# A change to a kernel

A Trainium2 kernel in Tile. Each change is traced through the code before it is run; then its result is given, and at the end why.

## The inputs

The reference program's inputs, by name, type and shape:

~~~text
L0_attn_x: float32 [16, 256, 128]
L0_attn_Wq: float32 [128, 128]
L0_attn_bq: float32 [128]
L0_attn_Wk: float32 [128, 32]
L0_attn_bk: float32 [32]
L0_attn_Wv: float32 [128, 32]
L0_attn_bv: float32 [32]
L0_attn_Wo: float32 [128, 128]
L0_attn_bo: float32 [128]
L0_attn_g1: float32 [128]
L0_attn_b1: float32 [128]
L0_attn_Wf1: float32 [128, 512]
L0_attn_bf1: float32 [512]
L0_attn_Wf2: float32 [512, 128]
L0_attn_bf2: float32 [128]
L0_attn_g2: float32 [128]
L0_attn_b2: float32 [128]
L0_ffn_gate_w: float32 [8, 128]
L0_ffn_w1: float32 [8, 448, 128]
L0_ffn_w2: float32 [8, 128, 448]
L0_ffn_w3: float32 [8, 448, 128]
~~~

## The kernel

This version passes the check below. Parts that the changes do not touch are left out, as marked.

~~~python
from contextlib import ExitStack
import numpy as np
import concourse.bass as bass
import concourse.tile as tile
from concourse import mybir
from concourse._compat import with_exitstack
from concourse.bass import ts
from concourse.masks import make_identity
F32 = mybir.dt.float32
BF16 = mybir.dt.bfloat16
F16 = mybir.dt.float16
I32 = mybir.dt.int32
AF = mybir.ActivationFunctionType
ALU = mybir.AluOpType
AX = mybir.AxisListType
B, T, D = 16, 256, 128
H, KVH, HD = 16, 4, 8
GRP = H // KVH
WIN = 32
DFF = 512
E, F = 8, 448
EPS = 1e-5
JITTER2 = 0.02
NEG = -(2.0**100)
BELOW_ALL = -3e38
P = 128
R = 2
NB = B // R
BT = R * T // P
RQ = 4
NQ = B // RQ
QB = RQ // R
NU = 2
UT = NB // NU * BT
SB = T // WIN
GD = KVH * HD
KEYS = 2 * WIN
NFC = 4
FT = F - 3 * P
NDF = DFF // P
NTOK = B * T
TT = NTOK // P
TOP = 2
NSLOT = TOP * TT + E - 1
SG = 4
NW_BUF = 3
WCH = 4
ROW = D + 2
WEXP = 2 * F + NFC * D
WQ, WK, WKS, WV = 0, 256, 288, 320
NW = 352
COLS = ["g1", "b1", "g2", "b2"]
def _packs(*groups):
    out = []
    for g in groups:
        parts, c0 = {}, 0
        for name, *shape in g:
            parts[name] = (c0, shape)
            c0 += int(np.prod(shape))
        out.append({"parts": parts, "width": c0})
    return out
PACKS = _packs(
# ... lines 63 to 71 left out
def attn_moe_kernel(ctx: ExitStack, tc: tile.TileContext, a: dict, out: bass.AP):
    nc = tc.nc
    const = ctx.enter_context(tc.tile_pool(name="const", bufs=1))
    sb = ctx.enter_context(tc.tile_pool(name="sb", bufs=2))
    sm = ctx.enter_context(tc.tile_pool(name="sm", bufs=3))
    dram = ctx.enter_context(tc.tile_pool(name="dram", bufs=1, space=bass.MemoryType.DRAM))
    pa = ctx.enter_context(tc.tile_pool(name="pa", bufs=5, space=bass.MemoryType.PSUM))
    ph = ctx.enter_context(tc.tile_pool(name="ph", bufs=2, space=bass.MemoryType.PSUM))
    py = ctx.enter_context(tc.tile_pool(name="py", bufs=1, space=bass.MemoryType.PSUM))
    def bc(ap, axis, n):
        shape = list(ap.shape)
        shape.insert(axis, n)
        return ap.unsqueeze(axis).to_broadcast(shape)
    def bank(name):
        return pa.tile([P, 512], F32, tag="pa", name=name)
    def quarter(r):
        return slice(32 * r, 32 * r + 32)
# ... lines 89 to 91 left out
    def pack(k, where, tag=None):
        t = where.tile(
            [P, PACKS[k]["width"]], F32, tag=tag or f"pack{k}", name=f"pack{k}", bufs=1
        )
        nc.sync.dma_start(t, a[f"pack{k}"])
        for name, (c0, shape) in PACKS[k]["parts"].items():
            v = t[:, c0 : c0 + int(np.prod(shape))]
            if len(shape) == 2:
                v = v.rearrange("p (a b) -> p a b", b=shape[1])
            packs[name] = v
    xs = [sb.tile([P, BT, D], F32, tag="x", name=f"x_{n}", bufs=NB) for n in range(NB)]
# ... lines 103 to 109 left out
    gate, cols, first, lower = (packs[k] for k in ("gate", "cols", "first", "lower"))
    tile_start, keep, spare = (packs[k] for k in ("tile_start", "keep", "spare"))
    numbers = packs["numbers"]
    wall, cosk, sink = (packs[k] for k in ("wall", "cosk", "sink"))
# ... lines 114 to 116 left out
    ident = const.tile([P, P], F32, tag="ident", name="ident")
    make_identity(nc, ident)
    ones = const.tile([P, P], F32, tag="ones", name="ones")
    nc.vector.memset(ones, 1.0)
    eps = const.tile([P, 2], F32, tag="eps", name="eps")
    nc.vector.memset(eps[:, 0:1], EPS)
    nc.vector.memset(eps[:, 1:2], EPS * EPS)
    power = const.tile([P, QB * BT], F32, tag="power", name="power")
    nc.vector.memset(power, -0.5)
    def col(name):
        k = COLS.index(name)
        return cols[:, k : k + 1]
    table = dram.tile([NTOK, ROW], F32, tag="table", name="table")
# ... lines 130 to 132 left out
    def after(i, last, why):
        tc.add_manual_dep(
            i.ins, last.ins.name,
            mybir.DependencyInfo(mybir.DependencyClass.Sync, mybir.DependencyReason.DATA),
            reason=why,
        )
    def add(*some):
        for i in some:
            for last in adds[-1]:
                after(i, last, "they may share rows")
        adds.append(some)
    def stats(src, n, name):
        st = sm.tile([P, n, 6], F32, tag=f"ln_st{n}", name=f"st_{name}", bufs=1)
        mv = sm.tile([P, n, 2], F32, tag=f"ln_mv{n}", name=f"mv_{name}")
        for t in range(n):
            nc.vector.bn_stats(st[:, t, :], src(t))
        for t in range(n):
            nc.vector.bn_aggr(mv[:, t, :], st[:, t, :])
        return mv
    def small(n, tag, name):
        return sm.tile([P, n], F32, tag=f"ln_{tag}{n}", name=f"{tag}_{name}")
    sg = const.tile([P, TT], F32, tag="sg", name="sg")
    counts = const.tile([P, NU, E], F32, tag="counts", name="counts")
    hots = const.tile([P, TOP, TT, E], F32, tag="hots", name="hots")
    places = const.tile([P, TT, E], F32, tag="places", name="places")
    number_of = const.tile([P, TT], F16, tag="number_of", name="number_of")
# ... lines 159 to 161 left out
    def tokens(n):
        return lambda t: xs[n][:, t, :]
    def moments(u):
        n = UT
        st = sm.tile([P, n, 6], F32, tag="st_all", name=f"st_{u}", bufs=2)
# ... lines 167 to 170 left out
        m2 = sm.tile([P, n], F32, tag="m2", name=f"m2_{u}", bufs=2)
        dv = sm.tile([P, 2, n], F32, tag="dv", name=f"dv_{u}", bufs=2)
# ... lines 173 to 177 left out
        roots = sm.tile([P, 2, n], F32, tag="roots", name=f"roots_{u}", bufs=2)
# ... lines 179 to 182 left out
        r = const.tile([P, 2, n], F32, tag=f"r{u}", name=f"r_{u}")
        nc.vector.reciprocal(r, roots)
        sh = const.tile([P, 2, n], F32, tag=f"sh{u}", name=f"sh_{u}")
# ... lines 186 to 188 left out
        nc.vector.tensor_tensor(sg[:, ts(u, n)], roots[:, 1], r[:, 0], ALU.mult)
    def norm_on(eng, dst, src, scale, shift):
        if eng is nc.scalar:
            nc.scalar.activation(dst, src, AF.Identity, bias=shift, scale=scale)
        else:
            eng.tensor_scalar(dst, src, scale, shift, ALU.mult, ALU.add)
    def rows_in(u, some, eng):
        r, sh = norm[u]
        if u not in xns:
            xns[u] = sb.tile([P, UT, ROW], F32, tag="xn", name=f"xn_{u}", bufs=NU)
        for t in some:
            norm_on(
                eng, xns[u][:, t, 0:D], xs[(u * UT + t) // BT][:, t % BT, :],
                r[:, 0, t : t + 1], sh[:, 0, t : t + 1],
            )
    def turn(n, engines):
        u, k = divmod(n, NB // NU)
        r, sh = norm[u]
        rows = sb.tile([P, BT, D], F32, tag="rows", name=f"rows_n{n}", bufs=4)
# ... lines 208 to 216 left out
        nT[n] = sb.tile([P, BT * P], F32, tag="nT", name=f"nT_{n}", bufs=NB)
# ... lines 218 to 222 left out
    def by_token(u):
        g = sb.tile([P, BT * P], F32, tag="gT", name=f"g_{u}", bufs=5)
        nc.scalar.copy(g, routed[u])
        pg = ph.tile([P, BT, NB // NU, 32], F32, tag="ph", name=f"pg_{u}")
        for t in range(BT):
            nc.tensor.transpose(pg[:, t].rearrange("p k e -> p (k e)"), g[:, ts(t, P)], ident)
        routed[u] = pg
    def tmp(shape, tag, name, dt=F32):
        return sm.tile([P, *shape], dt, tag=f"r_{tag}", name=f"{tag}_{name}", bufs=NU)
    def route(u):
        pg = routed.pop(u)
        s, dif, ex, fac = (
            v[:, k] for v in (
                sb.tile([P, 2, TOP, UT, E], F32, tag="pT", name=f"{name}_{u}", bufs=8)
# ... lines 237 to 239 left out
        few = sb.tile([P, 4, UT * E], F32, tag="pT", name=f"few_{u}", bufs=8)
# ... lines 241 to 272 left out
        pp = ph.tile([P, 2, E * UT], F32, tag="ph", name=f"pplace_{u}")
# ... lines 274 to 296 left out
        big = sb.tile([P, TOP, UT, E], F32, tag="rope", name=f"big_{u}", bufs=3)
# ... lines 298 to 309 left out
        at = const.tile([P, 2, TOP, UT], F16, tag=f"at{u}", name=f"at_{u}")
# ... lines 311 to 335 left out
    own = const.tile([P, NSLOT], I32, tag="own", name="own")
    fresh = const.tile([P, NSLOT], I32, tag="fresh", name="fresh")
    first_of = const.tile([P, NSLOT], F32, tag="first_of", name="first_of")
    token = const.tile([P, NSLOT], I32, tag="token", name="token")
    row = const.tile([P, NSLOT], I32, tag="row", name="row")
    lane = {}
    ramp = sb.tile([P, P, UT], F16, tag="kb", name="ramp", bufs=1)
    def in_lanes(u):
        for c in range(TOP):
            tag = (("qb", "vb"), ("oT", "x2"))[u][c]
            lane[u, c] = v = sb.tile([P, P, UT], F16, tag=tag, name=f"lane_{u}_{c}", bufs=1)
            nc.vector.tensor_tensor(v, ramp, bc(found_at[u][:, 1, c], 1, P), ALU.is_equal)
    def slots():
# ... lines 349 to 364 left out
        for u in range(NU):
            big = sb.tile([P, TOP, UT, E], F32, tag="rope", name=f"base_{u}", bufs=3)
# ... lines 367 to 376 left out
        found = py.tile([P, TOP, NSLOT], F32, tag="py", name="found")
        for c in range(TOP):
            for u in range(NU):
                v = sb.tile([P, NSLOT, UT], F16, tag="gT", name=f"tile_{u}_{c}", bufs=5)
# ... lines 381 to 391 left out
        past = sb.tile([P, NSLOT, E], F32, tag="gT", name="past", bufs=5)
# ... lines 393 to 400 left out
    def tokens_of(found):
        sum_f = tmp([NSLOT], "sum_f", 0)
        nc.vector.tensor_copy(sum_f, found[:, 1])
        nc.vector.tensor_tensor(sum_f, found[:, 0], sum_f, ALU.add)
        nc.vector.scalar_tensor_tensor(token, sum_f, 0.0, sum_f, ALU.is_gt, ALU.subtract)
        nc.vector.tensor_scalar(token, token, NTOK - 1, None, ALU.bitwise_and)
        empty = tmp([NSLOT], "empty", 0)
        nc.vector.scalar_tensor_tensor(empty, sum_f, 0.0, spare, ALU.is_equal, ALU.mult)
        nc.vector.tensor_tensor(row, token, empty, ALU.add)
        nc.vector.tensor_scalar(first_of, found[:, 0], 0.0, None, ALU.not_equal)
    def number(src, high, why):
        return nc.values_load(
            src, engines=[mybir.EngineType.SP], min_val=0, max_val=high,
            skip_runtime_bounds_check_because=why,
        )
    class Experts:
        def __init__(self):
            self.group, self.w, self.xT, self.th, self.it, self.ready = {}, {}, {}, {}, {}, []
            self.p, self.wt = {}, {}
            self.its = [
                const.tile([P, NFC, P], F32, tag=f"it{k}", name=f"it_{k}") for k in range(2)
            ]
            self.ws = [
                const.tile([P, WEXP], F32, tag=f"wexp{k}", name=f"w_{k}") for k in range(NW_BUF)
            ]
            for it in self.its:
                nc.vector.memset(it[FT:P, 3], 0.0)
        def fetch(self, j):
# ... lines 429 to 431 left out
            if c == 0:
                self.group[g] = sb.tile([P, SG, ROW], F32, tag="slx", name=f"slx_{g}", bufs=3)
# ... lines 434 to 441 left out
        def notes(self, g):
            s = self.group[g]
            n = min(SG, NSLOT - g * SG)
            wt = sm.tile([P, SG], F32, tag="wt", name=f"wt_{g}")
            nc.vector.tensor_tensor(
                wt[:, 0:n], first_of[:, g * SG : g * SG + n], s[:, 0:n, D + 1], ALU.mult
            )
            nc.vector.tensor_tensor(wt[:, 0:n], wt[:, 0:n], s[:, 0:n, D], ALU.add)
            self.wt[g] = wt
# ... lines 451 to 463 left out
        def rows(self, j):
            self.px = py.tile([P, P], F32, tag="py", name=f"pxs_{j}")
            nc.tensor.transpose(self.px, self.group[j // SG][:, j % SG, 0:D], ident)
        def rows_copy(self, j):
            self.xT[j] = xT = sb.tile([P, P], F32, tag="slxT", name=f"slxT_{j}", bufs=3)
            nc.scalar.copy(xT, self.px)
        def chunks(self, name):
            return ph.tile([P, NFC, P], F32, tag="ph", name=name)
        def up(self, j, k):
            n = NFC - k
            if k == 0:
                self.p[j, 0] = self.chunks(f"p_{j}")
            for c in range(n):
                nc.tensor.matmul(
                    self.p[j, k][:, c, :], lhsT=self.w[j][:, ts(NFC * k + c, P)], rhs=self.xT[j],
                    start=True, stop=True,
                )
        def gate(self, j):
            p = self.p.pop((j, 0))
            self.th[j] = th = sb.tile([P, NFC, P], F32, tag="th", name=f"th_{j}")
            nc.scalar.activation(th, p, AF.Tanh, scale=0.5)
            nc.vector.scalar_tensor_tensor(th, th, 1.0, p, ALU.add, ALU.mult)
            self.it[j] = it = self.its[j % len(self.its)]
            nc.vector.tensor_tensor(it[0:FT, 3], p[FT:P, 3], th[0:FT, 3], ALU.mult)
        def gated(self, j):
            nc.vector.tensor_tensor(
                self.it[j][:, 0:3], self.p.pop((j, 1))[:, 0:3], self.th.pop(j)[:, 0:3], ALU.mult
            )
        def down(self, j):
            self.p[j + 1, 1] = p = self.chunks(f"y_{j}")
            if j < 0:
                return
            w, it = self.w.pop(j), self.it.pop(j)
            for c in range(NFC):
                nc.tensor.matmul(
                    p[:, 3], lhsT=it[:, c, :], rhs=w[:, 2 * F + c * D : 2 * F + (c + 1) * D],
                    start=(c == 0), stop=(c == NFC - 1),
                )
        def scaled(self, j):
            if j < 0:
                return
            y = sb.tile([P, D], F32, tag="sly", name=f"sly_{j}", bufs=7)
            c0 = j % SG
            nc.scalar.mul(y, self.p[j + 1, 1][:, 3], self.wt[j // SG][:, c0 : c0 + 1])
            self.ready.append((j, y))
        def send(self):
            if not self.ready:
# ... lines 511 to 521 left out
        def begin(self):
            self.fetched = []
            self.weights(0)
            for j in range(2 * SG):
                self.fetch(j)
            for j in range(1, NW_BUF):
                self.weights(j)
        def first_half(self, j):
            self.fetch(j + 2 * SG)
            self.send()
            self.up(j, 0)
            if j + 2 < NSLOT:
                self.rows(j + 2)
        def after_first(self, j):
            self.gate(j)
            if j + 2 < NSLOT:
                self.rows_copy(j + 2)
            if j % SG == 0 and j > 0:
                self.notes(j // SG)
        def second_half(self, j):
            self.down(j - 1)
            self.up(j, 1)
            if 0 < j and j - 1 + NW_BUF < NSLOT:
                self.weights(j - 1 + NW_BUF)
        def after_second(self, j):
            self.scaled(j - 1)
            self.gated(j)
    wallg = const.tile([P, NW], F32, tag="wallg", name="wallg")
    bias = const.tile([P, 11], F32, tag="bias", name="bias")
    bo2 = const.tile([P, D], F32, tag="bo2", name="bo2")
    wf1g = const.tile([P, DFF], F32, tag="wf1g", name="wf1g")
    bf1g = const.tile([P, NDF], F32, tag="bf1g", name="bf1g")
    ohb = const.tile([P, P], BF16, tag="ohb", name="ohb")
    mkb = const.tile([P, 6 * P], BF16, tag="mkb", name="mkb")
    def fold():
        nc.vector.tensor_scalar(wallg, wall, col("g1"), None, ALU.mult)
        nc.vector.tensor_copy(ohb, packs["oh"])
        nc.vector.tensor_copy(mkb, packs["mk"])
        yield
        pb = bank("pbias")
        for k in range(10):
            for r in range(RQ):
# ... lines 564 to 570 left out
        yield
        nc.vector.tensor_tensor(bias[:, 0:10], pb[:, 0:10], qbias[:, 0:10], ALU.add)
        nc.vector.tensor_tensor(bias[0:GD, 10:11], pb[0:GD, 10:11], qbias[0:GD, 10:11], ALU.add)
        yield
        bvr = sb.tile([GD, P], F32, tag="hT", name="bvr", bufs=1)
        nc.vector.tensor_scalar(bvr, ones[0:GD, :], bias[0:GD, 10:11], None, ALU.mult)
        nc.vector.tensor_scalar(wf1g, wf1, col("g2"), None, ALU.mult)
        yield
        po = bank("pbo")
        for j in range(GRP):
            nc.tensor.matmul(
                po[:, 0:D], lhsT=bvr, rhs=wo[0:GD, j, :], start=(j == 0), stop=(j == GRP - 1)
            )
        pf = bank("pbf")
        for c in range(NDF):
            nc.tensor.matmul(
                pf[:, c : c + 1], lhsT=wf1[:, ts(c, P)], rhs=col("b2"), start=True, stop=True
            )
        yield
        nc.vector.tensor_tensor(bo2, po[:, 0:D], bo, ALU.add)
        nc.vector.tensor_tensor(bf1g, pf[:, 0:NDF], bf1, ALU.add)
    def weave(*parts):
        parts = list(parts)
        while parts:
            for g in list(parts):
                if next(g, True):
                    parts.remove(g)
    class Task:
        def __init__(self, eng, cost, write, after, lag, key):
            self.eng, self.cost, self.write, self.key = eng, cost, write, key
            self.after = [(t, lag if t.eng != eng else 0) for t in after]
            self.opened, self.at, self.kind = [], None, None
    class Plan:
        def __init__(self, **sizes):
            self.sizes, self.rings = sizes, {k: [] for k in sizes}
            self.tasks, self.slot, self.key, self.scale = [], 0, 0.0, 1.0
            self.left = {"PE": 0.0, "DVE": 0.0, "ACT": 0.0, "POOL": 0.0}
            self.gelu, self.exps = False, 0
        def add(self, eng, cost, write, after=(), lag=1, opens=(), kind=None):
            t = Task(eng, cost, write, after, lag, self.key)
            t.kind = kind
            t.opened = [(ring, []) for ring in opens]
            if eng in ("PE", "DVE"):
                self.key += cost * self.scale
            self.tasks.append(t)
            return t
        def start(self, key, scale):
            self.key, self.scale = key, scale
        def room(self, t):
            want = {}
            for ring, _ in t.opened:
                k = len(self.rings[ring]) + want.get(ring, 0) - self.sizes[ring]
                want[ring] = want.get(ring, 0) + 1
                if k >= len(self.rings[ring]):
                    return False
                if k >= 0 and any(r.at is None for r in self.rings[ring][k]):
                    return False
            return True
        def ready(self, t):
            if t.kind == "scores" and self.gelu or t.kind == "first" and self.exps:
                return False
            return self.room(t) and all(
                d.at is not None and d.at + lag <= self.slot for d, lag in t.after
            )
        def write(self, t):
            t.write()
            t.at = self.slot
            self.left[t.eng] -= t.cost
            for ring, readers in t.opened:
                self.rings[ring].append(readers)
            if t.kind in ("first", "last"):
                self.gelu = t.kind == "first"
            self.exps += {"scores": RQ, "exp": -1}.get(t.kind, 0)
            self.tasks.remove(t)
        def run(self, eng, more):
            self.left[eng] = min(self.left[eng], 0.0) + more
            while self.left[eng] > 0.0:
                t = next((t for t in self.tasks if t.eng == eng and self.ready(t)), None)
                if t is None:
                    return
                self.write(t)
        def half(self, follow=None, **more):
            self.tasks.sort(key=lambda t: t.key)
            for eng in ("ACT", "DVE", "POOL"):
                self.run(eng, more[eng])
            if follow:
                follow()
            self.run("PE", more["PE"])
            self.slot += 1
    def do(f, *args):
        return lambda: f(*args)
    def read(t, k, by):
        t.opened[k][1].append(by)
    class Quad:
        def __init__(self, q):
            self.q = q
            self.pr, self.pT, self.ps, self.po, self.mx = {}, {}, {}, {}, {}
            self.normed, self.pt, self.hT, self.gT, self.pf = {}, {}, {}, {}, {}
        def seq(self, r):
            return nT[QB * self.q + r // R][:, ts(r % R, T)]
        def project(self, to, w0):
            for r in range(RQ):
                nc.tensor.matmul(
                    to[quarter(r)], lhsT=wallg[:, w0 : w0 + GD], rhs=self.seq(r),
                    start=True, stop=True,
                )
        def keys_values(self):
            self.pk, self.pv = bank(f"pk_{self.q}"), bank(f"pv_{self.q}")
            self.project(self.pk[:, 0:T], WK)
            self.project(self.pk[:, T : 2 * T], WKS)
            self.project(self.pv[:, 0:T], WV)
        def turn_by(self, plain, swapped, k, name):
            c = sb.tile([P, T], F32, tag="rope", name=f"c{name}", bufs=3)
            nc.vector.scalar_tensor_tensor(c, plain, bias[:, k : k + 1], cosk, ALU.add, ALU.mult)
            s = sb.tile([P, T], F32, tag="rope", name=f"s{name}", bufs=3)
            nc.vector.scalar_tensor_tensor(
                s, swapped, bias[:, k + 1 : k + 2], sink, ALU.add, ALU.mult
            )
            return c, s
        def keys(self):
            c, s = self.turn_by(self.pk[:, 0:T], self.pk[:, T : 2 * T], 2 * GRP, f"k_{self.q}")
            self.k = sb.tile([P, T], F32, tag="k", name=f"k_{self.q}", bufs=1)
            nc.vector.tensor_tensor(self.k, c, s, ALU.add)
        def spread(self, name):
            v, m = (self.k, 0) if name == "kb" else (self.pv[:, 0:T], KVH)
            to = sb.tile([P, SB, KVH, WIN], F32, tag=name, name=f"{name}_{self.q}", bufs=1)
            for g in range(KVH):
                nc.scalar.mul(
                    to[:, :, g, :], v.rearrange("p (i k) -> p i k", k=WIN),
                    kmask[:, m + g : m + g + 1],
                )
            setattr(self, name, to)
        def query_products(self, j2):
            self.pq = bank(f"pq_{self.q}_{j2}"), bank(f"pqs_{self.q}_{j2}")
            for jj in range(2):
                for k in range(2):
                    self.project(self.pq[k][:, ts(jj, T)], WQ + GD * (4 * j2 + 2 * jj + k))
        def queries(self, j2):
            if j2 == 0:
                self.qb = sb.tile([P, SB, GRP, WIN], F32, tag="qb", name=f"qb_{self.q}", bufs=1)
            for jj in range(2):
                j = 2 * j2 + jj
                c, s = self.turn_by(*(v[:, ts(jj, T)] for v in self.pq), 2 * j, f"q_{self.q}_{j}")
                nc.vector.tensor_tensor(
                    self.qb[:, :, j, :], *(v.rearrange("p (i q) -> p i q", q=WIN) for v in (c, s)),
                    ALU.add,
                )
        def turned_values(self):
            self.pvt = [bank(f"pvt_{self.q}_{h}") for h in range(2)]
            for i in range(SB):
                nc.tensor.transpose(
                    self.pvt[i // 4][:, ts(i % 4, P)], self.vd[:, i].rearrange("p g k -> p (g k)"),
                    ident,
                )
        def values_by_key(self):
            self.vb = sb.tile([P, SB, P], F32, tag="vb", name=f"vb_{self.q}", bufs=1)
            for h, pt in enumerate(self.pvt):
                nc.scalar.copy(self.vb[:, 4 * h : 4 * h + 4], pt.rearrange("p (i c) -> p i c", c=P))
        def scores(self, i2):
            ps = [bank(f"ps_{self.q}_{i2}_{r}") for r in range(RQ)]
            for r in range(RQ):
                nc.tensor.matmul(
                    ps[r], lhsT=ohb[quarter(r), :],
                    rhs=mkb[quarter(r), 256 * (i2 > 0) :][:, 0:512], start=True, stop=False,
                )
            for s in range(2):
                i = 2 * i2 + s
                c0 = 0 if i else P
                for r in range(RQ):
                    nc.tensor.matmul(
                        ps[r][:, 2 * P * s + c0 : 2 * P * (s + 1)],
                        lhsT=self.qb[quarter(r), i].rearrange("p j q -> p (j q)"),
                        rhs=self.kb[quarter(r), max(i - 1, 0) : i + 1].rearrange(
                            "p c g k -> p (c g k)"
                        ),
                        start=False, stop=(s == 1),
                    )
            for r in range(RQ):
                self.ps[r, i2] = ps[r].rearrange("p (s c g k) -> p s c g k", s=2, c=2, g=KVH)
        def tops(self, i2, r):
            v = self.ps[r, i2]
            self.mx[r, i2] = mx = sm.tile(
                [P, 2, KVH], F32, tag="mx", name=f"mx_{self.q}_{i2}_{r}", bufs=12
            )
            nc.vector.tensor_reduce(
                mx, v.rearrange("p s c g k -> p s g c k"), AX.XY, ALU.max, negate=True
            )
        def weights_tile(self, i2, r):
            self.pr[r, i2] = v = sb.tile(
                [P, 2, 2, KVH, WIN], F32, tag="pr", name=f"pr_{self.q}_{r}_{i2}", bufs=8
            )
            return v
        def less_top(self, i2, r):
            self.tops(i2, r)
            v, mx, to = self.ps.pop((r, i2)), self.mx.pop((r, i2)), self.weights_tile(i2, r)
            for s in range(2):
                nc.vector.tensor_tensor(to[:, s], v[:, s], bc(bc(mx[:, s], 1, 2), 3, WIN), ALU.add)
        def exp(self, i2, r):
            if (r, i2) in self.pr:
                v = self.pr[r, i2]
                nc.scalar.activation(v, v, AF.Exp)
                return
            v, mx, to = self.ps.pop((r, i2)), self.mx.pop((r, i2)), self.weights_tile(i2, r)
            for s in range(2):
                c0 = 0 if i2 + s else 1
                for g in range(KVH):
                    nc.scalar.activation(
                        to[:, s, c0:, g], v[:, s, c0:, g], AF.Exp, bias=mx[:, s, g : g + 1]
                    )
        def turned(self, i2, r):
            k0 = 0 if i2 else 1
            pp = bank(f"ppt_{self.q}_{r}_{i2}")
            v = self.pr.pop((r, i2))
            for k in range(k0, 4):
                nc.tensor.transpose(
                    pp[:, ts(k, P)], v[:, k // 2, k % 2].rearrange("p g k -> p (g k)"), ident
                )
            self.pT[r, i2] = pp
        def turned_copy(self, i2, r):
            k0 = 0 if i2 else 1
            t = sb.tile([P, 4, P], F32, tag="pT", name=f"pT_{self.q}_{r}_{i2}", bufs=8)
            nc.scalar.copy(
                t[:, k0:], self.pT[r, i2][:, P * k0 :].rearrange("p (k q) -> p k q", q=P)
            )
            self.pT[r, i2] = t
        def values(self, i2):
            self.po[i2] = po = bank(f"po_{self.q}_{i2}")
            todo = [(s, c) for s in range(2) for c in (1, 0) if 2 * i2 + s - 1 + c >= 0]
            for z in range(2):
                for k, (s, c) in enumerate(todo):
                    for r in range(RQ):
                        nc.tensor.matmul(
                            po[quarter(r), ts(2 * z + s, P)],
                            lhsT=gones if z else self.vb[:, 2 * i2 + s - 1 + c, quarter(r)],
                            rhs=self.pT[r, i2][:, 2 * s + c, :],
                            start=(k == 0 and not z), stop=(k == len(todo) - 1 and z == 1),
                        )
        def over_sums(self, i2):
            if i2 == 0:
                self.oT = sb.tile([P, GRP, T], F32, tag="oT", name=f"oT_{self.q}", bufs=1)
            rz = sb.tile([P, 2 * P], F32, tag="rope", name=f"rz_{self.q}_{i2}", bufs=3)
            nc.vector.reciprocal(rz, self.po[i2][:, 2 * P : 4 * P])
            nc.vector.tensor_tensor(
                self.oT[:, :, ts(i2, 2 * WIN)].rearrange("p j (i q) -> p i j q", q=WIN),
                *(
                    v.rearrange("p (i j q) -> p i j q", j=GRP, q=WIN)
                    for v in (self.po.pop(i2)[:, 0 : 2 * P], rz)
                ),
                ALU.mult,
            )
        def out_products(self):
            self.px = px = [bank(f"px_{self.q}_{r}") for r in range(RQ)]
            for h in range(2):
                for j in range(GRP):
                    for r in range(RQ):
                        nc.tensor.matmul(
                            px[r][:, ts(h, D)], lhsT=self.oT[quarter(r), j, ts(h, P)],
                            rhs=wo[quarter(r), j, :], start=(h == 0 and j == 0),
                            stop=(h == 1 and j == GRP - 1),
                        )
        def normed_in(self, n):
            t0 = BT * (n % (NB // NU))
            return xns[n * NU // NB][:, t0 : t0 + BT, 0:D]
        def residual(self, b):
            n = QB * self.q + b
            if b == 0:
                self.x2 = sb.tile([P, QB * BT, D], F32, tag="x2", name=f"x2_{self.q}", bufs=1)
            for r in range(R):
                c = slice(BT * b + 2 * r, BT * b + 2 * r + 2)
                nc.vector.tensor_tensor(
                    self.x2[:, c], self.px[R * b + r][:, 0 : 2 * D].rearrange("p (c d) -> p c d", d=D),
                    self.normed_in(n)[:, 2 * r : 2 * r + 2], ALU.add,
                )
        def moments(self):
            mv = stats(lambda t: self.x2[:, t, :], QB * BT, f"c{self.q}")
            self.ve = small(QB * BT, "ve", self.q)
            nc.vector.tensor_scalar(self.ve, mv[:, :, 1], EPS, None, ALU.add)
            self.mean = mv[:, :, 0]
        def root(self):
            self.rs = small(QB * BT, "rs", self.q)
            nc.gpsimd.tensor_tensor(self.rs, self.ve, power, ALU.pow)
        def shift(self):
            self.sh = small(QB * BT, "shc", self.q)
            nc.vector.scalar_tensor_tensor(self.sh, self.mean, -1.0, self.rs, ALU.mult, ALU.mult)
        def rows(self, b, eng, some):
            if eng is nc.scalar:
                self.normed[b] = sb.tile([P, BT, D], F32, tag="rows", name=f"f{self.q}_{b}", bufs=4)
            for t in some:
                c = BT * b + t
                norm_on(
                    eng, self.normed[b][:, t, :], self.x2[:, c, :], self.rs[:, c : c + 1],
                    self.sh[:, c : c + 1],
                )
        def turned_rows(self, b):
            self.pt[b] = bank(f"pt_f{self.q}_{b}")
            for t in range(BT):
                nc.tensor.transpose(self.pt[b][:, ts(t, P)], self.normed[b][:, t, :], ident)
        def rows_copy(self, b):
            self.hT[b] = sb.tile([P, BT * P], F32, tag="hT", name=f"hT_{self.q}_{b}", bufs=1)
            nc.scalar.copy(self.hT[b], self.pt[b])
        def hidden(self, b, c):
            self.gT[b, c] = pf = bank(f"pf_{self.q}_{b}_{c}")
            nc.tensor.matmul(pf, lhsT=wf1g[:, ts(c, P)], rhs=self.hT[b], start=True, stop=True)
        def gelu(self, b, c):
            t = sb.tile([P, 512], F32, tag="gT", name=f"gT_{self.q}_{b}_{c}", bufs=5)
            nc.scalar.activation(t, self.gT[b, c], AF.Gelu, bias=bf1g[:, c : c + 1])
            self.gT[b, c] = t
        def ffn_products(self, b, t):
            if t == 0:
                self.pf[b] = bank(f"pff_{self.q}_{b}")
            for c in range(NDF):
                nc.tensor.matmul(
                    self.pf[b][:, ts(t, D)], lhsT=self.gT[b, c][:, ts(t, P)], rhs=wf2[:, c, :],
                    start=(c == 0), stop=(c == NDF - 1),
                )
        def ffn_added(self, b):
            x = xs[QB * self.q + b]
            nc.vector.tensor_tensor(x, self.pf[b].rearrange("p (c d) -> p c d", d=D), x, ALU.add)
        def core(self, add, ahead):
            pk = add("PE", 1.3, self.keys_values, ahead, lag=0, opens=("pa", "pa", "k", "kb", "vd"))
            vd = add("ACT", 1.7, do(self.spread, "vd"), [pk])
            kr = add("DVE", 1.2, self.keys, [pk])
            kb = add("ACT", 1.7, do(self.spread, "kb"), [kr])
            qs = []
            for j2 in range(GRP // 2):
                pq = add(
                    "PE", 1.75, do(self.query_products, j2), qs, lag=0,
                    opens=("pa", "pa") if j2 else ("pa", "pa", "qb"),
                )
                first_ = pq if j2 == 0 else first_
                qs = [add("DVE", 2.4, do(self.queries, j2), [pq])]
                read(pq, 0, qs[0])
                read(pq, 1, qs[0])
            vt = add("PE", 0.9, self.turned_values, [vd], opens=("pa", "pa", "vb"))
            vb = add("ACT", 1.2, self.values_by_key, [vt])
            for k, t in enumerate((kr, vd, kb)):
                read(pk, k, t)
            read(pk, 4, vt)
            read(vt, 0, vb)
            read(vt, 1, vb)
            done = []
            for i2 in range(SB // 2):
                ps = add("PE", 1.1, do(self.scores, i2), [kb, *qs], opens=("pa",) * RQ, kind="scores")
                tops = []
                for r in range(RQ):
                    tops.append(
                        add("DVE", 0.72, do(self.tops, i2, r), [ps]) if r < 2
                        else add("DVE", 1.55, do(self.less_top, i2, r), [ps], opens=("pr",))
                    )
                turns_ = []
                for r in range(RQ):
                    ex = add(
                        "ACT", 0.65 if r >= 2 else 1.5, do(self.exp, i2, r), [tops[r]],
                        opens=() if r >= 2 else ("pr",), kind="exp",
                    )
                    read(ps, r, tops[r] if r >= 2 else ex)
                    t = add("PE", 0.44, do(self.turned, i2, r), [ex], opens=("pa", "pT"))
                    read(tops[r] if r >= 2 else ex, 0, t)
                    turns_.append((t, add("ACT", 0.6, do(self.turned_copy, i2, r), [t])))
                    read(t, 0, turns_[-1][1])
                po = add("PE", 1.9, do(self.values, i2), [vb, *(c for _, c in turns_)],
                         opens=("pa",) if i2 else ("pa", "oT"))
                for t, _ in turns_:
                    read(t, 1, po)
                on = add("DVE", 0.9, do(self.over_sums, i2), [po])
                read(po, 0, on)
                self.heads = po if i2 == 0 else self.heads
                done.append(on)
            read(pk, 3, ps)
            read(first_, 2, ps)
            read(vt, 2, po)
            self.last_scores = ps
            self.done = done
        def ffn(self, add, biased):
            blocks = range(QB)
            xb = [
                add("POOL", 1.3, do(self.biased_in, b), biased) for b in blocks
            ]
            px = add("PE", 1.2, self.out_products, self.done, opens=("pa",) * RQ + ("x2",))
            read(self.heads, 1, px)
            x2 = [
                add("DVE", 0.85, do(self.residual, b), [px, xb[b]])
                for b in blocks
            ]
            for r in range(RQ):
                read(px, r, x2[r // R])
            keep = [add("POOL", 1.3, do(self.residual_out, b), [x2[b]], lag=2) for b in blocks]
            plan.start(self.q + 1.8, 1 / 28)
            mo = add("DVE", 3.6, self.moments, x2)
            root = add("POOL", 1.7, self.root, [mo], lag=2)
            sh = add("DVE", 0.35, self.shift, [root], lag=3)
            ges = []
            for b in blocks:
                ra = add("ACT", 0.9, do(self.rows, b, nc.scalar, (0, 2)), [sh], opens=("rows",))
                rd = add("DVE", 0.8, do(self.rows, b, nc.vector, (1, 3)), [ra], lag=0)
                pt = add("PE", 0.44, do(self.turned_rows, b), [ra, rd], opens=("pa", "hT"))
                read(ra, 0, pt)
                ht = add("ACT", 0.6, do(self.rows_copy, b), [pt])
                read(pt, 0, ht)
                for t in (ra, rd):
                    read(px, RQ, t)
                behind, hidden, ges = ges[-1:], [], []
                for c in range(NDF):
                    f = add("PE", 0.87, do(self.hidden, b, c), [ht], opens=("pa", "gT"))
                    g = add(
                        "ACT", 2.0 if c == 0 else 0.7, do(self.gelu, b, c),
                        [f, *(ges[-1:] or behind)], kind={0: "first", NDF - 1: "last"}.get(c),
                    )
                    read(f, 0, g)
                    read(pt, 1, f)
                    hidden.append(f)
                    ges.append(g)
                prev = []
                for t in range(BT):
                    g = add(
                        "PE", 0.9, do(self.ffn_products, b, t), [*ges, *prev],
                        opens=() if t else ("pa",),
                    )
                    prev = [g]
                    first_ = g if t == 0 else first_
                for f in hidden:
                    read(f, 1, g)
                fa = add("DVE", 0.75, do(self.ffn_added, b), [g, keep[b]])
                read(first_, 0, fa)
            add("POOL", 3.0, self.finish, [fa], lag=2)
            read(px, RQ, keep[-1])
        def biased_in(self, b):
            xn = self.normed_in(QB * self.q + b)
            nc.gpsimd.tensor_tensor(xn, xn, bc(bo2, 1, BT), ALU.add)
        def residual_out(self, b):
            x = xs[QB * self.q + b]
            nc.gpsimd.tensor_tensor(x, x, self.x2[:, ts(b, BT), :], ALU.add)
        def finish(self):
            blocks = range(QB * self.q, QB * self.q + QB)
            add(*(nc.gpsimd.dma_start(out=out_blk[n], in_=xs[n], accum_op=ALU.add) for n in blocks))
    BUSY = 48
    PLENTY = dict(ACT=3.0, DVE=3.0, POOL=0.0, PE=3.0)
    engines = mybir.EngineType
    with tc.manual_schedule(
        engines={engines.SP, engines.Pool, engines.PE, engines.DVE, engines.Activation}
    ):
        experts = Experts()
        routes = [route(u) for u in range(NU)]
        parts = [moments(u) for u in range(NU)]
        turns = []
        folds, finding = fold(), slots()
        act, dve, pool = nc.scalar, nc.vector, nc.gpsimd
        plan = Plan(
            pa=5, pr=8, pT=8, gT=5, rows=4, k=1, kb=1, vd=1, qb=1, vb=1, oT=1, x2=1, hT=1
        )
        quads = [Quad(q) for q in range(NQ)]
        folding = []
        for q, quad in enumerate(quads):
            plan.start(q, 1 / 56)
            quad.core(plan.add, [quads[q - 1].last_scores] if q else [])
            if q == 0:
                f = plan.add("DVE", 0.8, lambda: next(folds))
                f = plan.add("PE", 2.0, lambda: next(folds), [f], opens=("pa", "pa"))
                b = plan.add("DVE", 0.5, lambda: next(folds, None), [f])
                for _, readers in f.opened:
                    readers.append(b)
                folding.append(b)
            plan.start(q + 1, 1 / 28)
            quad.ffn(plan.add, folding)
        early = [t for t in plan.tasks if t.eng == "PE"][:2]
        pool.tensor_copy(number_of, numbers)
        busy = bank("busy")
        for _ in range(BUSY):
            nc.tensor.matmul(busy[:, 0:P], lhsT=ones, rhs=ones, start=True, stop=True)
        next(parts[0])
        next(parts[0])
        next(parts[1])
        next(parts[0])
        for n in range(NB + 2):
            if n < NB:
                turns.append(
                    turn(n, (act, pool, pool, pool) if n < NB // NU else (dve, dve, pool, pool))
                )
                next(turns[n])
            if n == 1:
                next(parts[1])
                next(parts[1])
                next(parts[0], None)
                next(parts[1], None)
            if 1 <= n <= NB:
                next(turns[n - 1])
            if n >= 2:
                next(turns[n - 2], None)
            if n == NB // NU + 1:
                by_token(0)
        by_token(1)
        weave(routes[0])
        weave(routes[0])
        pool.tensor_copy(ramp, bc(packs["lanes"], 2, UT))
        next(folds)
        weave(routes[1], routes[0])
        rows_in(0, range(0, 8), act)
        weave(routes[1])
        rows_in(0, range(8, UT), act)
        rows_in(1, range(0, 8), act)
        next(folds)
        for t in early:
            plan.write(t)
        weave(routes[1], routes[0])
        weave(finding, routes[1])
        rows_in(1, range(8, UT), pool)
        in_lanes(0)
        weave(routes[0], routes[1])
        in_lanes(1)
        weave(finding)
        next(folds)
        experts.begin()
        plan.slot = 1
        for _ in range(2):
            plan.half(**PLENTY)
        experts.notes(0)
        for j in range(2):
            experts.rows(j)
            experts.rows_copy(j)
        per_half = sum(t.cost for t in plan.tasks if t.eng == "PE") / (2 * NSLOT - 24)
        for j in range(NSLOT):
            experts.first_half(j)
            plan.half(
                lambda: experts.after_first(j), ACT=2.0, DVE=1.6, POOL=0.0, PE=per_half
            )
            experts.second_half(j)
            plan.half(
                lambda: experts.after_second(j), ACT=2.0, DVE=1.6, POOL=1.5, PE=per_half
            )
        experts.down(NSLOT - 1)
        experts.scaled(NSLOT - 1)
        while experts.ready:
            experts.send()
        while plan.tasks:
            plan.half(ACT=3.0, DVE=3.0, POOL=3.0, PE=3.0)
def _shape_constants():
    dims = HD // 2
# ... lines 1108 to 1119 left out
    def by_strip(v):
        v = np.where(v, 0.0, NEG).reshape(P, 2, 1, WIN)
        return np.broadcast_to(v, (P, 2, KVH, WIN)).reshape(P, -1)
    mk = [by_strip(valid & (key >= WIN)), by_strip(valid), by_strip(valid)]
    tok = np.arange(TT)[None, :] * P + p[:, None]
    c = {
        "cosk": cos,
        "sink": sin,
        "kmask": np.concatenate([own * scale, own], axis=1),
        "gones": p[:, None] // WIN == np.arange(GD)[None, :] // HD,
        "mk": np.concatenate(mk, axis=1),
        "oh": row == np.arange(P)[None, :] % WIN,
        "first": np.broadcast_to(E - np.arange(E), (P, E)),
        "lower": np.triu(np.ones((P, P)), 1),
        "tile_start": np.broadcast_to(np.arange(NSLOT), (P, NSLOT)),
        "keep": np.broadcast_to(np.tile(np.arange(UT) > 0, E), (P, E * UT)),
# ... lines 1136 to 1140 left out
def _laid_out(i):
    def swap(w):
        return w.reshape(-1, w.shape[-1] // HD, 2, HD // 2)[:, :, ::-1].reshape(w.shape)
    def heads(w):
        both = np.stack([w, swap(w)], axis=1).reshape(-1, 2, KVH, GRP, HD)
        return both.transpose(0, 3, 1, 2, 4).reshape(-1, 2 * H * HD)
    def rows(v):
        return np.tile(v.reshape(-1, GD).T, (RQ, 1))
    i = {k.split("_", 2)[2]: np.asarray(v) for k, v in i.items()}
    bq, bk, bv = i["bq"][None], i["bk"][None], i["bv"][None]
    wo = i["Wo"].reshape(KVH, GRP, HD, D).transpose(0, 2, 1, 3).reshape(GD, GRP, D)
    return {
        "x": i["x"],
# ... lines 1154 to 1161 left out
        "wo": np.tile(wo, (P // GD, 1, 1)),
# ... lines 1163 to 1177 left out
def kernel(**inputs):
# ... lines 1179 to 1183 left out
    named = {**_laid_out(inputs), **_shape_constants()}
    for k, g in enumerate(PACKS):
        named[f"pack{k}"] = np.concatenate(
            [np.asarray(named.pop(n), np.float32).reshape(P, -1) for n in g["parts"]], axis=1
        )
    for name, v in named.items():
        v = np.ascontiguousarray(v)
        arrays[f"in_{name}_dram"] = v
        args[name] = nc.dram_tensor(
            f"in_{name}_dram", v.shape, mybir.dt.from_np(v.dtype), kind="ExternalInput"
        ).ap()
    out = nc.dram_tensor("out_0_dram", (NTOK + P, D), F32, kind="ExternalOutput").ap()
# ... lines 1196 to 1200 left out
~~~

## The check

Each version is built for the chip and then run in the instruction-level simulator with its race detector on. The run must end, and the outputs must be finite and agree with the reference within bounds. A version can fail by a data race, a semaphore race, a deadlock, NaN or inf, wrong values, a read of memory that it has not written, or a refusal by the build. The simulator fills memory that was never written with NaN and refuses most reads of bytes that still belong to an earlier tile. Tile gives a tile its slot at its first write; tiles of one tag take their slots in the order in which the code first writes them, while other ready work may be reordered; a deadlock over slots is found when the kernel is built.

## Change 1, to the kernel above

~~~diff
--- before.py
+++ after.py
@@ -666,6 +666,7 @@
             self.q = q
             self.pr, self.pT, self.ps, self.po, self.mx = {}, {}, {}, {}, {}
             self.normed, self.pt, self.hT, self.gT, self.pf = {}, {}, {}, {}, {}
+            self.cq = {}
         def seq(self, r):
             return nT[QB * self.q + r // R][:, ts(r % R, T)]
         def project(self, to, w0):
@@ -674,12 +675,31 @@
                     to[quarter(r)], lhsT=wallg[:, w0 : w0 + GD], rhs=self.seq(r),
                     start=True, stop=True,
                 )
-        def keys_values(self):
-            self.pk, self.pv = bank(f"pk_{self.q}"), bank(f"pv_{self.q}")
+        def key_products(self):
+            self.pk = bank(f"pk_{self.q}")
             self.project(self.pk[:, 0:T], WK)
             self.project(self.pk[:, T : 2 * T], WKS)
+        def value_products(self):
+            self.pv = bank(f"pv_{self.q}")
             self.project(self.pv[:, 0:T], WV)
+        def copied(self, plain, swapped, k):
+            tag, n = ("cq", 5) if self.q else ("pr", 8)
+            c = sb.tile([P, 2, T], F32, tag=tag, name=f"c{self.q}_{k}", bufs=n)
+            for n, v in enumerate((plain, swapped)):
+                nc.scalar.activation(c[:, n], v, AF.Identity, bias=bias[:, k + n : k + n + 1])
+            return c[:, 0], c[:, 1]
+        def keys_copied(self):
+            self.ck = self.copied(self.pk[:, 0:T], self.pk[:, T : 2 * T], 2 * GRP)
+        def queries_copied(self, j2):
+            self.cq[j2] = [
+                self.copied(*(v[:, ts(jj, T)] for v in self.pq), 2 * (2 * j2 + jj))
+                for jj in range(2)
+            ]
         def turn_by(self, plain, swapped, k, name):
+            if self.q < AHEAD:
+                for v, by in ((plain, cosk), (swapped, sink)):
+                    nc.vector.tensor_tensor(v, v, by, ALU.mult)
+                return plain, swapped
             c = sb.tile([P, T], F32, tag="rope", name=f"c{name}", bufs=3)
             nc.vector.scalar_tensor_tensor(c, plain, bias[:, k : k + 1], cosk, ALU.add, ALU.mult)
             s = sb.tile([P, T], F32, tag="rope", name=f"s{name}", bufs=3)
@@ -688,7 +708,8 @@
             )
             return c, s
         def keys(self):
-            c, s = self.turn_by(self.pk[:, 0:T], self.pk[:, T : 2 * T], 2 * GRP, f"k_{self.q}")
+            v = self.ck if self.q < AHEAD else (self.pk[:, 0:T], self.pk[:, T : 2 * T])
+            c, s = self.turn_by(*v, 2 * GRP, f"k_{self.q}")
             self.k = sb.tile([P, T], F32, tag="k", name=f"k_{self.q}", bufs=1)
             nc.vector.tensor_tensor(self.k, c, s, ALU.add)
         def spread(self, name):
@@ -710,7 +731,8 @@
                 self.qb = sb.tile([P, SB, GRP, WIN], F32, tag="qb", name=f"qb_{self.q}", bufs=1)
             for jj in range(2):
                 j = 2 * j2 + jj
-                c, s = self.turn_by(*(v[:, ts(jj, T)] for v in self.pq), 2 * j, f"q_{self.q}_{j}")
+                v = [v[:, ts(jj, T)] for v in self.pq] if self.q >= AHEAD else self.cq[j2][jj]
+                c, s = self.turn_by(*v, 2 * j, f"q_{self.q}_{j}")
                 nc.vector.tensor_tensor(
                     self.qb[:, :, j, :], *(v.rearrange("p (i q) -> p i q", q=WIN) for v in (c, s)),
                     ALU.add,
@@ -887,25 +909,33 @@
             x = xs[QB * self.q + b]
             nc.vector.tensor_tensor(x, self.pf[b].rearrange("p (c d) -> p c d", d=D), x, ALU.add)
         def core(self, add, ahead):
-            pk = add("PE", 1.3, self.keys_values, ahead, lag=0, opens=("pa", "pa", "k", "kb", "vd"))
-            vd = add("ACT", 1.7, do(self.spread, "vd"), [pk])
-            kr = add("DVE", 1.2, self.keys, [pk])
+            soon = self.q < AHEAD
+            first = [] if soon else ahead
+            pk = add("PE", 0.9, self.key_products, first, lag=0, opens=("pa",))
+            pv = add("PE", 0.45, self.value_products, first, lag=0, opens=("pa", "vd"))
+            vd = add("ACT", 1.7, do(self.spread, "vd"), [pv])
+            kc = add("ACT", 0.9, self.keys_copied, [pk]) if soon else pk
+            kr = add("DVE", 1.2, self.keys, [kc], opens=("k", "kb"))
+            read(pk, 0, kc if soon else kr)
             kb = add("ACT", 1.7, do(self.spread, "kb"), [kr])
-            qs = []
+            qs, pqs = [], []
             for j2 in range(GRP // 2):
-                pq = add(
-                    "PE", 1.75, do(self.query_products, j2), qs, lag=0,
-                    opens=("pa", "pa") if j2 else ("pa", "pa", "qb"),
-                )
-                first_ = pq if j2 == 0 else first_
-                qs = [add("DVE", 2.4, do(self.queries, j2), [pq])]
-                read(pq, 0, qs[0])
-                read(pq, 1, qs[0])
+                pq = add("PE", 1.75, do(self.query_products, j2), [*first, *qs[-1:]], lag=0, opens=("pa", "pa"))
+                qc = add("ACT", 1.8, do(self.queries_copied, j2), [pq]) if soon else pq
+                qs.append(add(
+                    "DVE", 2.4, do(self.queries, j2), [qc, *qs], opens=() if j2 else ("qb",)
+                ))
+                pqs += [pq, qc]
+                for n in range(2):
+                    read(pq, n, qc if soon else qs[-1])
             vt = add("PE", 0.9, self.turned_values, [vd], opens=("pa", "pa", "vb"))
             vb = add("ACT", 1.2, self.values_by_key, [vt])
-            for k, t in enumerate((kr, vd, kb)):
-                read(pk, k, t)
-            read(pk, 4, vt)
+            self.early = [pk, kc, *pqs] if soon else []
+            if self.q == 0:
+                self.early = [pk, pv, vd, *self.early[1:]]
+            read(pv, 0, vd)
+            read(pv, 1, vt)
+            read(kr, 0, kb)
             read(vt, 0, vb)
             read(vt, 1, vb)
             done = []
@@ -936,8 +966,8 @@
                 read(po, 0, on)
                 self.heads = po if i2 == 0 else self.heads
                 done.append(on)
-            read(pk, 3, ps)
-            read(first_, 2, ps)
+            read(kr, 1, ps)
+            read(qs[0], 0, ps)
             read(vt, 2, po)
             self.last_scores = ps
             self.done = done
@@ -1003,7 +1033,7 @@
         def finish(self):
             blocks = range(QB * self.q, QB * self.q + QB)
             add(*(nc.gpsimd.dma_start(out=out_blk[n], in_=xs[n], accum_op=ALU.add) for n in blocks))
-    BUSY = 48
+    BUSY, AHEAD = 48, 2
     PLENTY = dict(ACT=3.0, DVE=3.0, POOL=0.0, PE=3.0)
     engines = mybir.EngineType
     with tc.manual_schedule(
@@ -1032,7 +1062,6 @@
                 folding.append(b)
             plan.start(q + 1, 1 / 28)
             quad.ffn(plan.add, folding)
-        early = [t for t in plan.tasks if t.eng == "PE"][:2]
         pool.tensor_copy(number_of, numbers)
         busy = bank("busy")
         for _ in range(BUSY):
@@ -1063,14 +1092,16 @@
         weave(routes[0])
         pool.tensor_copy(ramp, bc(packs["lanes"], 2, UT))
         next(folds)
+        next(folds)
         weave(routes[1], routes[0])
         rows_in(0, range(0, 8), act)
         weave(routes[1])
+        next(folds)
         rows_in(0, range(8, UT), act)
         rows_in(1, range(0, 8), act)
-        next(folds)
-        for t in early:
-            plan.write(t)
+        for quad in quads:
+            for t in quad.early:
+                plan.write(t)
         weave(routes[1], routes[0])
         weave(finding, routes[1])
         rows_in(1, range(8, UT), pool)
@@ -1078,9 +1109,8 @@
         weave(routes[0], routes[1])
         in_lanes(1)
         weave(finding)
-        next(folds)
         experts.begin()
-        plan.slot = 1
+        plan.slot, plan.left = 1, dict.fromkeys(plan.left, 0.0)
         for _ in range(2):
             plan.half(**PLENTY)
         experts.notes(0)
~~~

### Trace

1. Hunks in order.
 - `Quad` gains `self.cq`.
 - `keys_values` splits into `key_products` and `value_products`, one `pa` bank each.
 - `copied` adds [P,2,T] F32 tiles: tag `pr` (bufs 8) for quad 0, tag `cq` (bufs 5) otherwise. `turn_by` multiplies in place when `self.q < AHEAD`.
 - `keys` and `queries` choose their source, either the copies or PSUM.
 - `core` has new tasks, and the rings `k`, `kb`, `vd` and `qb` are opened by other tasks than before; the `early` lists are built there.
 - The last reads of `kb` and `qb` attach to `kr` and `qs[0]`.
 - `AHEAD = 2`; the old `early` is gone. The `next(folds)` calls move up, and early tasks are written per quad.
 - `plan.left` is reset.

2. Fold order. The yields give: #1 `wallg`, `ohb`, `mkb`; #2 `pb`; #3 `bias`; #4 `bvr`, `wf1g`; #5 `po`, `pf`; #6 `bo2`, `bf1g`. The new text calls #1 and #2 after `ramp`, and #3 after `weave(routes[1])`. The early loop comes later, so `bias=bias[:, k + n : k + n + 1]` reads columns 0 to 9 after `nc.vector.tensor_tensor(bias[:, 0:10], ...)`. The plan lambdas still get #4, #5 and #6. Part of #2 is left out; what is printed of it fits.

3. The name `n` in `copied`. `tag, n = ("cq", 5) ...` is used in `bufs=n` before `for n, v in enumerate(...)` rebinds it. Columns are k and k+1: keys 8 and 9; queries 0,1 then 2,3 for j2=0, and 4,5 then 6,7 for j2=1. The old code used the same pairs.

4. Values and legality. ScalarE reads fp32 PSUM and writes fp32 SBUF as 1.0·x+bias. VectorE then does `tensor_tensor(v, v, by, ALU.mult)` with output and first input identical and dense. The result is (plain+bias)·cosk, as before. Both inputs start at partition 0, so the two-quadrant hazard that the Trainium skill's VectorE page describes does not arise. The final add reads `c[:, 0]` and `c[:, 1]`, each [P,T], which the `(i q)` rearrange accepts.

5. Early list. For q=0, `self.early = [pk, pv, vd, *self.early[1:]]` gives pk, pv, vd, kc, pq0, qc0, pq1, qc1. For q=1 it is pk, kc, pq0, qc0, pq1, qc1. Each qc precedes the next pq, so `self.pq` is read before it is replaced. `nT[4..7]` for quad 1 exist: the loop to `NB + 2` finishes every turn first.

6. Banks by hand, `pa` bufs 5. Is there a cycle when more than five are taken? `pb` is read in #3. Then pk(1), pv(2), pq0(3,4). pq1 needs two: bank 5 and one that pk or pv frees, whose only readers, kc and vd, are already on ScalarE. Quad 1 pk takes the next bank freed; both readers, kc and vd, are written. Quad 1 pq0 and pq1 wait on quad 0 copies, all written. Total 11 banks, each old one with its last reader earlier in program order, and no copy waits on a later PE task. No cycle there.

7. Ring bookkeeping after early. `Plan.write` skips `room` but appends to the rings. The last five `pa` entries have readers qc or kc with `at = 0`, so `room` sees them free. `plan.left` is negative after early; the new `dict.fromkeys(plan.left, 0.0)` clears it.

8. Tag `pr`: five quad 0 copies, which `Plan` does not count, then weight tiles. Weight tiles 1 to 3 find free slots; the fourth needs copy 1, read by `keys`. `scores` depends on `[kb, *qs]`, and `qs` now holds both queries tasks (it is appended to). All DVE readers of the five copies are therefore written before any `less_top` or `exp`. Size: 2·256·4 = 2048 bytes, equal to [2,2,4,32] F32. Tag `cq` has exactly five tiles and is never reused.

9. Tags with one buffer. `lane` tiles use `qb`, `vb`, `oT` and `x2`, written after early. No early task creates any of these: `self.qb` is made in `queries`, run later. `ramp` sits in `kb`, and the early list creates no `kb` tile. The early `vd` tile is new at this place; whether a pack in the unprinted lines occupies tag `vd` is not visible. Printed users of `vd` are only the quads.

10. Quad 1 lost its dependency on `last_scores`. Can its tiles overtake quad 0's? pv opens `vd`, whose quad 0 reader is vt (`read(pv, 1, vt)`). kr opens `k`, `kb`; readers are kb's spread (`read(kr, 0, kb)`) and the last scores (`read(kr, 1, ps)`). `qs[0]` opens `qb`, read by the last scores. vt still opens `vb` with reader the last values. So every second tile is issued after the first's final reader, and Tile supplies the semaphore.

11. Could the plan stall for ever? Quad 1 pv holds one bank until vd, which needs only pv. Quad 1 queries hold no bank. For q≥2, pk and both pq wait on `ahead`, so `kb` and `qb` are free when kr and `qs[0]` want them, and `k`'s reader is written too, since the scores depend on it. The second pq waits on `qs[-1:]`. The ffn openings are unchanged. The `while plan.tasks` loop has no blocked ring on the printed paths.

12. Names: `first` in `core` is a local; `route` keeps the outer pack. `AHEAD` is bound in the enclosing function before `core` runs. `t.opened[k]` indices: pk has only 0, pv 0 and 1, kr 0 and 1, qs[0] 0, vt 0 to 2. All reads match.

13. Space. `cq` adds 5·2048 = 10240 bytes. `sb` tiles: x 16384, rope 3072, xn 16640, rows 8192, nT 16384, gT 11360, pT 16384, pr 16384, the six 4 KiB tags 24576, k 1024, hT 2048, slx 6240, slxT 1536, th 4096, sly 3584, cq 10240: 158144. Printed `const` is about 33470. Packs, by the shapes their uses imply, are near 16300 if none shares a slot, and printed `sm` tiles about 3700. The sum is near 211600 against about 208 KiB (the Trainium skill's SBUF page gives about 208 KiB usable). The margin is thin, with some `tmp` tiles unseen; on the other side `pack(..., tag)` lets dead packs share slots. This total cannot be formed exactly. A refusal for space stays possible.

14. Weighing. Ordering, banks, rings, values and names all close. The riskiest new access is the reuse of `pr` slots behind the quad 0 copies; `[kb, *qs]` on the scores task closes it. Open risks are the exact SBUF total and an unseen occupant of `vd`, neither shown to fail. The forecast is a pass, with a build refusal for space as the first alternative.

Verdict before the run: it passes the check (chance of passing: 79 in 100).

### Result

The version passed the check. It also gave the right result on a Trainium2 chip.

## Why change 1 passed

A near version deadlocked:

~~~text
DeadlockException: Deadlock detected!
Tile lane_0_1_704 (needed by I-705, InstTensorTensor from kernel.py::347) is waiting for a slot of tag 'vb' of pool 'sb' (bufs=1); all of that tag's slots are held by vb_0_588.
If the tiles on a line above must be live at the same time, raise bufs= for their tag or give some of them another tag.
  line 1226, in kernel: with _tile.TileContext(nc) as tc:
~~~

From that version to this one:

~~~diff
--- before.py
+++ after.py
@@ -933,5 +933,5 @@
             self.early = [pk, kc, *pqs] if soon else []
             if self.q == 0:
-                self.early = [pk, pv, vd, *self.early[1:], vt, vb]
+                self.early = [pk, pv, vd, *self.early[1:]]
             read(pv, 0, vd)
             read(pv, 1, vt)
~~~

The delicate place is the early list. Its tasks are written before `in_lanes(0)`, and the lane tiles borrow the one-buffer tags `qb`, `vb`, `oT` and `x2` ahead of the quads. An early task may therefore create no tile of those tags. `self.early = [pk, pv, vd, *self.early[1:]]` keeps to this: it creates only `pa` banks, the `vd` tile and copies under `pr`. Quad 1's list adds `pa` banks and five `cq` tiles.

The near version appended `vt, vb`. `values_by_key` then wrote `vb_0` before `lane_0_1`. The last reader of `vb_0` is `values`, which needs the scores, and those need `queries` on VectorE. `queries` is written by `plan.half`, after the lane instruction on the same in-order queue. So the slot could not come free before the lane tile was written, as the message says: `lane_0_1_704` waits for `vb`, held by `vb_0_588`. That slot rule comes from the check's text and the message. In the passing version the lane tile takes `vb` first and the quad's tile follows.

The other risk is quad 0's copies, which occupy five `pr` slots that `Plan` does not count. It closes because `scores` waits on `[kb, *qs]`, so every reader of the copies is written before a weight tile is created.

The trace in hindsight. The forecast was right. Step 9 decided it: the early tasks create no tile of the tags that the lane tiles borrow. Steps 6, 8 and 10 close the bank, `pr` and second-quad risks; the recount gives 11 early banks, five copies of 2048 bytes for each of two quads, and matching readers. The `sb` sum of 158144 bytes in step 13 also recounts.

One detail of step 5 is false. With `QB = RQ // R` equal to 2, `self.seq` of quad 1 reads `nT[2]` and `nT[3]`, not `nT[4..7]`. The slip changes nothing, since the loop to `NB + 2` finishes every turn before the early tasks are written. Step 2 rests partly on left-out lines of `fold`; step 13 rests on inferred pack sizes and unseen `tmp` tiles; step 9 left a possible other user of tag `vd` open. The result settles that the tiles fit and that no unseen `vd` tile blocks the build.

To carry over. When tasks are moved ahead of code that borrows one-buffer tags, list the tags each moved task first writes, and check that the last reader of each such tile can be issued before the borrower's first write.
